# Layer norm, windowed attention, ternary feed-forward and residual on eight cores

A Trainium2 kernel in raw Bass for eight cores, and a series of changes to it. Each change is traced through the code, then its result is given.

Each of eight cores takes 4096 tokens with a halo as 33 tiles of 128 rows. `stats`, `rstd` and `normalise` apply the layer norm, and the tiles are transposed into three `xnt` regions, by the tensor engine at first and by DMA inside the step loop. `q_job` and `k_job` project blocks of up to four windows of 122 queries, and `v_job` one window at a time, through three PSUM banks of `p_p`, and `scores`, `mask_max`, `exps`, `weights` and `att_v` form the windowed attention. `f_proj` and `o_proj` accumulate the ternary feed-forward and the output projection in `p_f`, and `out_add` adds them to `xr`, which holds the residual and the bias row. `Queues` gives every engine one instruction list; `do` and `dma` count semaphore increments, and `need` appends a wait for a recorded count.

## The reference

~~~python
import numpy as np
import jax
import jax.numpy as jnp
def _softmax(x, axis=-1):
    return jax.nn.softmax(x, axis=axis)
def _gelu(x):
    return jax.nn.gelu(x, approximate=True)
def _silu(x):
    return jax.nn.silu(x)
def _sigmoid(x):
    return jax.nn.sigmoid(x)
def _layernorm(x, axis=-1, eps=1e-5):
    m = jnp.mean(x, axis=axis, keepdims=True)
    v = jnp.var(x, axis=axis, keepdims=True)
    return (x - m) / jnp.sqrt(v + eps)
def _scatter_add(tgt, idx, src, axis=0):
    return tgt.at[idx].add(src)
def _segment_sum(src, seg, n):
    return jax.ops.segment_sum(src, seg, n)
kernel_name = 'mk_prb_d1_jaxref_1024_a4d800'
def setup_inputs(seed: int = 0):
    np.random.seed(seed)
    _w = jnp.asarray
    def _L0_attn_setup():
        import jax, jax.numpy as jnp
        import numpy as np
        B, S, H = (2, 8192, 1024)
        NUM_HEADS = 16
        HEAD_DIM = H // NUM_HEADS
        KERNEL = 7
        DILATION = 1
        SCALE = 1.0 / np.sqrt(HEAD_DIM)
        key = jax.random.key(seed)
        ks = jax.random.split(key, 9)
        init = 0.02
        return {'hidden_states': jax.random.normal(ks[0], (B, S, H), dtype=jnp.float32), 'w_q': jax.random.normal(ks[1], (H, H), dtype=jnp.float32) * init, 'b_q': jnp.zeros((H,), dtype=jnp.float32), 'w_k': jax.random.normal(ks[2], (H, H), dtype=jnp.float32) * init, 'b_k': jnp.zeros((H,), dtype=jnp.float32), 'w_v': jax.random.normal(ks[3], (H, H), dtype=jnp.float32) * init, 'b_v': jnp.zeros((H,), dtype=jnp.float32), 'w_o': jax.random.normal(ks[4], (H, H), dtype=jnp.float32) * init, 'b_o': jnp.zeros((H,), dtype=jnp.float32)}
    _L0_attn_in = _L0_attn_setup()
    def _L0_ffn_setup():
        import jax, jax.numpy as jnp
        import numpy as np
        EPS = 1e-05
        @jax.custom_vjp
        def ste_quantize(w):
            scale = jnp.maximum(jnp.mean(jnp.abs(w)), EPS)
            return jnp.clip(jnp.round(w / scale), -1.0, 1.0)
        def _ste_fwd(w):
            return (ste_quantize(w), None)
        def _ste_bwd(_, g):
            return (g,)
        ste_quantize.defvjp(_ste_fwd, _ste_bwd)
        key = jax.random.key(seed)
        k1, k2 = jax.random.split(key)
        x = jax.random.normal(k1, (8, 8192, 1024), dtype=jnp.float32)
        weight = jax.random.normal(k2, (1024, 1024), dtype=jnp.float32) * 0.02
        return {'x': x, 'weight': weight}
    _L0_ffn_in = _L0_ffn_setup()
    _d = {
        "L0_attn_hidden_states": _L0_attn_in["hidden_states"],
        "L0_attn_w_q": _L0_attn_in["w_q"],
        "L0_attn_b_q": _L0_attn_in["b_q"],
        "L0_attn_w_k": _L0_attn_in["w_k"],
        "L0_attn_b_k": _L0_attn_in["b_k"],
        "L0_attn_w_v": _L0_attn_in["w_v"],
        "L0_attn_b_v": _L0_attn_in["b_v"],
        "L0_attn_w_o": _L0_attn_in["w_o"],
        "L0_attn_b_o": _L0_attn_in["b_o"],
        "L0_ffn_weight": _L0_ffn_in["weight"],
    }
    _x0 = _d["L0_attn_hidden_states"]
    _d["L0_attn_hidden_states"] = jax.random.normal(jax.random.fold_in(jax.random.key(seed), 1), (2, 16384, 1024), dtype=_x0.dtype)
    del _x0
    return _d
def reference(L0_attn_hidden_states, L0_attn_w_q, L0_attn_b_q, L0_attn_w_k, L0_attn_b_k, L0_attn_w_v, L0_attn_b_v, L0_attn_w_o, L0_attn_b_o, L0_ffn_weight):
    def _L0_attn_ref(hidden_states, w_q, b_q, w_k, b_k, w_v, b_v, w_o, b_o):
        import jax, jax.numpy as jnp
        import numpy as np
        B, S, H = (2, 8192, 1024)
        NUM_HEADS = 16
        HEAD_DIM = H // NUM_HEADS
        KERNEL = 7
        DILATION = 1
        SCALE = 1.0 / np.sqrt(HEAD_DIM)
        b, s, h = hidden_states.shape
        q = hidden_states @ w_q + b_q
        k = hidden_states @ w_k + b_k
        v = hidden_states @ w_v + b_v
        q = q.reshape(b, s, NUM_HEADS, HEAD_DIM).transpose(0, 2, 1, 3)
        k = k.reshape(b, s, NUM_HEADS, HEAD_DIM).transpose(0, 2, 1, 3)
        v = v.reshape(b, s, NUM_HEADS, HEAD_DIM).transpose(0, 2, 1, 3)
        offsets = (jnp.arange(KERNEL) - KERNEL // 2) * DILATION
        idx = jnp.arange(s)[:, None] + offsets[None, :]
        valid = (idx >= 0) & (idx < s)
        idx_c = jnp.clip(idx, 0, s - 1)
        k_win = k[:, :, idx_c, :]
        v_win = v[:, :, idx_c, :]
        scores = jnp.einsum('bhsd,bhskd->bhsk', q, k_win) * SCALE
        scores = jnp.where(valid[None, None], scores, -jnp.inf)
        attn = jax.nn.softmax(scores, axis=-1)
        out = jnp.einsum('bhsk,bhskd->bhsd', attn, v_win)
        out = out.transpose(0, 2, 1, 3).reshape(b, s, h)
        return out @ w_o + b_o
    def _L0_ffn_ref(x, weight):
        import jax, jax.numpy as jnp
        import numpy as np
        EPS = 1e-05
        @jax.custom_vjp
        def ste_quantize(w):
            scale = jnp.maximum(jnp.mean(jnp.abs(w)), EPS)
            return jnp.clip(jnp.round(w / scale), -1.0, 1.0)
        def _ste_fwd(w):
            return (ste_quantize(w), None)
        def _ste_bwd(_, g):
            return (g,)
        ste_quantize.defvjp(_ste_fwd, _ste_bwd)
        w_ternary = ste_quantize(weight)
        scale = jnp.maximum(jnp.mean(jnp.abs(weight)), EPS)
        return jnp.einsum('bsi,oi->bso', x, w_ternary * scale)
    x = L0_attn_hidden_states
    xn = _layernorm(x, axis=-1)
    x = x + _L0_attn_ref(xn, L0_attn_w_q, L0_attn_b_q, L0_attn_w_k, L0_attn_b_k, L0_attn_w_v, L0_attn_b_v, L0_attn_w_o, L0_attn_b_o) + _L0_ffn_ref(xn, L0_ffn_weight)
    return x
~~~

## The kernel

This version passes the check below.

~~~python
import contextlib
import ml_dtypes
import numpy as np
import concourse.bass as bass
import concourse.mybir as mybir
from concourse.bass_utils import run_bass_kernel_spmd
F32 = mybir.dt.float32
BF16 = mybir.dt.bfloat16
AF = mybir.ActivationFunctionType
ALU = mybir.AluOpType
AX = mybir.AxisListType
H = 1024
NH = 16
NC = 8
OWN = 4096
TQ = 122
KW = 128
NW = 34
BW = 4
NB = (NW + BW - 1) // BW
BQ = BW * TQ
BK = BQ + KW - TQ
NL = 33
NO = OWN // KW
RT = 5
RC = RT * KW
AR = 2 * KW
ROWS = NL * KW
NEG = -1.0e30
def nwin(b):
    return min(BW, NW - BW * b)
def own_rows(i):
    return min(TQ, OWN - TQ * i)
def first_tile(b):
    return BQ * b // KW
def last_tile(b):
    return (TQ * (BW * b + nwin(b)) + KW - TQ - 1) // KW
def out_block(t):
    return min(b for b in range(NB) if first_tile(b) <= t and t + 1 <= last_tile(b))
def out_step(t):
    return (KW * t + KW - 1) // TQ
class Queues:
    def __init__(self):
        self.items = {e: [] for e in ("sync", "gpsimd", "tensor", "vector", "scalar")}
        self.count = {}
        self.point = {}
        self.seen = {e: {} for e in self.items}
    def do(self, eng, f, key=None):
        sem = None
        if key is not None:
            sem = eng
            self.count[sem] = self.count.get(sem, 0) + 1
            self.point[key] = (sem, self.count[sem])
        self.items[eng].append((f, sem, 1))
    def dma(self, eng, slot, f, key):
        self.count[slot] = self.count.get(slot, 0) + 16
        self.point[key] = (slot, self.count[slot])
        self.items[eng].append((f, slot, 16))
    def need(self, eng, *keys):
        for key in keys:
            sem, value = self.point[key]
            if self.seen[eng].get(sem, 0) < value:
                self.seen[eng][sem] = value
                self.items[eng].append((None, sem, value))
def build_program():
    nc = bass.Bass("TRN2", target_bir_lowering=False)
    x_h = nc.dram_tensor("x", [ROWS, H], F32, kind="ExternalInput").ap()
    w_h = {n: nc.dram_tensor(n, [H, H], F32, kind="ExternalInput").ap()
           for n in ("wq", "wk", "wv", "wo", "wft")}
    bias_h = nc.dram_tensor("bias", [128, 24], F32, kind="ExternalInput").ap()
    bo_h = nc.dram_tensor("bo", [128, H], F32, kind="ExternalInput").ap()
    id_h = nc.dram_tensor("idm", [128, 128], BF16, kind="ExternalInput").ap()
    mk_h = nc.dram_tensor("mk", [128, 3 * KW], F32, kind="ExternalInput").ap()
    out_h = nc.dram_tensor("out", [OWN, H], F32, kind="ExternalOutput").ap()
    q = Queues()
    NX, NR, NP = 3, 4, 3
    tile_of = {out_step(t): t for t in range(NO)}
    slots = (["cm", "cb", "ci", "bo"] + [f"{n}{k}" for n in ("wq", "wk", "wv", "wo") for k in range(2)] + [f"x{k}" for k in range(5)] + [f"r{k}" for k in range(NR)]
             + [f"o{k}" for k in range(NR)] + [f"t{k}{j}" for k in range(3) for j in range(RT)] + [f"te{k}" for k in range(2)]
             + [f"f{k}" for k in range(8)])
    with contextlib.ExitStack() as st:
        def sb(name, cols, dt):
            return st.enter_context(nc.sbuf_tensor(name, [128, cols], dt))
        def ps(name, cols=1024, dt=F32):
            return st.enter_context(nc.psum_tensor(name, [128, cols], dt))
        w_b = {n: sb(n + "_b", 8 * H, BF16) for n in ("wq", "wk", "wv", "wo", "wft")}
        xnt = [sb(f"xnt{k}", 8 * RC, BF16) for k in range(3)]
        qt = [sb(f"qt{k}", 8 * BQ + 8, BF16) for k in range(2)]
        kt = [sb(f"kt{k}", 8 * BK, BF16) for k in range(2)]
        v_sb = [sb(f"v{k}", H, BF16) for k in range(2)]
        x_sb = [sb(f"x{k}", H, F32) for k in range(NX)]
        xn = [sb(f"xn{k}", H, BF16) for k in range(2)]
        sm = [sb(f"sm{k}", 8 * KW, F32) for k in range(2)]
        en = [sb(f"en{k}", 8 * KW, BF16) for k in range(2)]
        et2 = sb("et", 2 * H, BF16)
        et = [et2[:, H * k:H * k + H] for k in range(2)]
        idm = sb("idm_sb", 128, BF16)
        att = sb("att", 8 * AR, BF16)
        xr = [sb(f"xr{k}", H, F32) for k in range(NR)]
        brow = sb("brow", H, F32)
        mk = sb("mk_sb", 3 * KW, F32)
        bias = sb("bias_sb", 24, F32)
        bq8 = sb("bq8", 8, F32)
        bvb = sb("bvb", 8 * 128, BF16)
        ones = sb("ones", 128, F32)
        cst = sb("cst", 4, F32)
        bst = [sb(f"bst{k}", 12, F32) for k in range(2)]
        mv = [sb(f"mv{k}", 4, F32) for k in range(2)]
        nmx = [sb(f"nmx{k}", 8, F32) for k in range(2)]
        den = [sb(f"den{k}", 8, F32) for k in range(2)]
        rec = [sb(f"rec{k}", 8, F32) for k in range(2)]
        wab = sb("wab", 16, F32)
        p_p, p_s, p_f = ps("p_p", 512 * NP), ps("p_s"), ps("p_f")
        p_a = ps("p_a", 512)
        p_t = p_a[:, :].bitcast(BF16)
        wf32 = ([xr[k][:, :] for k in range(NR)]
                + [xnt[2][:, 2 * H * k:2 * H * k + 2 * H].bitcast(F32) for k in range(2)]
                + [et2[:, :].bitcast(F32), att[:, :].bitcast(F32)])
        sems = {n: st.enter_context(nc.semaphore("s_" + n))
                for n in ["sync", "gpsimd", "tensor", "vector", "scalar"] + slots}
        block = st.enter_context(nc.Block())
        def rows_of(b, c, row, n):
            lo = c * RC + row - KW * first_tile(b)
            return xnt[b % 3][:, lo:lo + n]
        def weight_load(n, half):
            cols = slice(512 * half, 512 * half + 512)
            for k in range(2):
                q.dma("gpsimd", f"{n}{half}", lambda e, k=k: e.dma_start(
                    w_b[n][:, 4 * k * H:(4 * k + 4) * H].rearrange("p (c n) -> p c n", c=4, n=H)[:, :, cols],
                    w_h[n][512 * k:512 * k + 512, cols].rearrange("(c p) n -> p c n", c=4, p=128)),
                    ("w", n, half))
        def constant_load():
            q.dma("sync", "cb", lambda e: e.dma_start(bias[:, :], bias_h[:, :]), "bias")
            q.dma("sync", "cm", lambda e: e.dma_start(mk[:, :], mk_h[:, :]), "mk")
        def consts():
            q.do("vector", lambda e: e.memset(ones[:, :], 1.0))
            q.do("vector", lambda e: e.memset(cst[:, 0:1], 1e-5))
            for k in range(2):
                q.do("vector", lambda e, k=k: e.memset(en[k][:, :], 0.0), "en0")
            for k in range(2):
                q.do("vector", lambda e, k=k: e.memset(qt[k][:, 8 * BQ:8 * BQ + 8], 0.0), "qt0")
            q.do("vector", lambda e: e.memset(cst[:, 1:2], -0.5), "cst")
        def bias_forms():
            q.need("vector", "bias")
            q.do("vector", lambda e: e.tensor_scalar_mul(bq8[:, :], bias[:, 0:8], 0.125), "bq8")
            q.do("vector", lambda e: e.tensor_copy(
                bvb[:, :].rearrange("p (c n) -> p c n", c=8, n=128),
                bias[:, 16:24][:, :, None].broadcast_to([128, 8, 128])), "bvb")
        def x_at(r):
            return {3: sm[0], 4: sm[1]}.get(r, x_sb[r % NX])
        def x_load(r):
            if r >= 5:
                q.need("sync", ("xn", {6: 0, 7: 1}.get(r, r - NX)))
            q.dma("sync", f"x{r % 5}", lambda e: e.dma_start(
                x_at(r)[:, :], x_h[KW * r:KW * r + KW, :]), ("x", r))
        def stats(r):
            xs, bs, m = x_at(r), bst[r % 2], mv[r % 2]
            q.need("vector", ("x", r), "cst")
            for k in range(2):
                q.do("vector", lambda e, k=k: e.bn_stats(
                    bs[:, 6 * k:6 * k + 6], xs[:, 512 * k:512 * k + 512]), ("bst", r, k))
            q.need("vector", ("bst", r, 1))
            if r >= 2:
                q.need("vector", ("xn", r - 2))
            q.do("vector", lambda e: e.bn_aggr(m[:, 0:2], bs[:, 0:12]), ("mv", r))
        def rstd(r):
            m = mv[r % 2]
            q.need("scalar", ("mv", r))
            q.do("scalar", lambda e: e.activation(
                m[:, 2:3], m[:, 1:2], AF.Ln, bias=cst[:, 0:1]), ("ln", r))
            q.need("scalar", ("ln", r))
            q.do("scalar", lambda e: e.activation(
                m[:, 3:4], m[:, 2:3], AF.Exp, scale=cst[:, 1:2]), ("rstd", r))
        def normalise(r):
            xs, m, xo = x_at(r), mv[r % 2], xn[r % 2]
            q.need("vector", ("rstd", r))
            if r >= 2:
                q.need("vector", *xn_read[r - 2])
            q.do("vector", lambda e: e.tensor_scalar(
                xo[:, :], xs[:, :], m[:, 0:1], m[:, 3:4], ALU.subtract, ALU.mult), ("xn", r))
        xn_read = {r: [] for r in range(NL)}
        def region_free(eng, b):
            if b == 2:
                q.need(eng, ("ternk", 4), ("ternk", 5))
            if b >= 3:
                t = max(t for t in range(NO) if out_block(t) == b - 3)
                q.need(eng, ("f", t), ("v", BW * (b - 3) + BW - 1), ("qk", b - 3))
        def region_at(b, r):
            lo = KW * (r - first_tile(b))
            return xnt[b % 3][:, :].rearrange("p (c n) -> p c n", c=8, n=RC)[:, :, lo:lo + KW]
        def xn_by_dma(b, r):
            q.need("sync", ("xn", r))
            region_free("sync", b)
            q.dma("sync", f"t{b % 3}{r - first_tile(b)}", lambda e: e.dma_start_transpose(region_at(b, r), xn[r % 2][:, :]),
                  ("xnt", b, r))
            xn_read[r].append(("xnt", b, r))
        t_last = []
        def xn_by_pe(r, *blocks):
            q.need("tensor", ("xn", r), "idm")
            if t_last:
                q.need("tensor", t_last[-1])
            for c in range(8):
                q.do("tensor", lambda e, c=c: e.transpose(
                    p_t[:, KW * c:KW * c + KW], xn[r % 2][:, 128 * c:128 * c + 128], idm[:, :]),
                    ("txn", r) if c == 7 else None)
            xn_read[r].append(("txn", r))
            for b in blocks:
                q.need("scalar", ("txn", r))
                q.do("scalar", lambda e, b=b: e.copy(
                    region_at(b, r), p_t.rearrange("p (c n) -> p c n", c=8, n=KW)), ("xnt", b, r))
                t_last.append(("xnt", b, r))
        jobs = [0]
        def next_bank():
            n = jobs[0]
            jobs[0] += 1
            if n >= NP:
                q.need("tensor", ("pev", n - NP))
            return n, p_p[:, 512 * (n % NP):512 * (n % NP) + 512]
        def tiles_of(b):
            return range(first_tile(b), last_tile(b) + 1)
        def q_job(b, c):
            n, bank = next_bank()
            m = TQ * nwin(b)
            q.need("tensor", ("w", "wq", c // 4), *[("xnt", b, r) for r in tiles_of(b)])
            for k in range(8):
                q.do("tensor", lambda e, k=k: e.matmul(
                    bank[:, 0:m],
                    w_b["wq"][:, k * H + 128 * c:k * H + 128 * c + 128],
                    rows_of(b, k, BQ * b + 3, m),
                    start=(k == 0), stop=(k == 7)), ("pj", n) if k == 7 else None)
            q.need("scalar", ("pj", n), "bq8")
            if b >= 2:
                q.need("scalar", ("s", BW * (b - 2) + BW - 1, 1))
            q.do("scalar", lambda e: e.activation(
                qt[b % 2][:, c * BQ:c * BQ + m], bank[:, 0:m], AF.Identity,
                bias=bq8[:, c:c + 1], scale=0.125), ("pev", n))
            q.point[("q", b, c)] = q.point[("pev", n)]
        def k_job(b, c, by="vector"):
            n, bank = next_bank()
            m = TQ * nwin(b) + KW - TQ
            q.need("tensor", ("w", "wk", c // 4), *[("xnt", b, r) for r in tiles_of(b)])
            for k in range(8):
                q.do("tensor", lambda e, k=k: e.matmul(
                    bank[:, 0:m],
                    w_b["wk"][:, k * H + 128 * c:k * H + 128 * c + 128],
                    rows_of(b, k, BQ * b, m),
                    start=(k == 0), stop=(k == 7)), ("pj", n) if k == 7 else None)
            q.point[("qk", b)] = q.point[("pj", n)]
            q.need(by, ("pj", n), "bias")
            if b >= 2:
                q.need(by, ("s", BW * (b - 2) + BW - 1, 1))
            to = kt[b % 2][:, c * BK:c * BK + m]
            if by == "vector":
                q.do("vector", lambda e: e.tensor_scalar(
                    to, bank[:, 0:m], bias[:, 8 + c:9 + c], None, ALU.add), ("pev", n))
            else:
                q.do("scalar", lambda e: e.activation(
                    to, bank[:, 0:m], AF.Identity, bias=bias[:, 8 + c:9 + c]), ("pev", n))
            q.point[("k", b, c)] = q.point[("pev", n)]
        v_open = {}
        def v_job(i, jh):
            b, w = divmod(i, BW)
            n, bank = next_bank()
            q.need("tensor", ("w", "wv", jh), *[("xnt", b, r) for r in tiles_of(b)])
            for k in range(8):
                q.do("tensor", lambda e, k=k: e.matmul(
                    bank, rows_of(b, k, TQ * i, KW),
                    w_b["wv"][:, k * H + 512 * jh:k * H + 512 * jh + 512],
                    start=(k == 0), stop=(k == 7)), ("pj", n) if k == 7 else None)
            if jh == 1:
                q.point[("v", i)] = q.point[("pj", n)]
            v_open[(i, jh)] = (n, bank)
        def v_evict(i, jh):
            n, bank = v_open.pop((i, jh))
            q.need("scalar", ("pj", n))
            if i >= 2:
                q.need("scalar", ("av", i - 2, 1))
            q.do("scalar", lambda e: e.copy(v_sb[i % 2][:, 512 * jh:512 * jh + 512], bank), ("pev", n))
            q.point[("vsb", i, jh)] = q.point[("pev", n)]
        def scores(i, hf):
            b, w = divmod(i, BW)
            q.need("tensor", "qt0")
            for c in range(4 * hf, 4 * hf + 4):
                q.need("tensor", ("q", b, min(c + 1, 7)), ("k", b, c))
            if i >= 1 or hf:
                q.need("tensor", ("sadd", i, 0) if hf else ("sadd", i - 1, 1))
            for c in range(4 * hf, 4 * hf + 4):
                for par in range(2):
                    col = 512 * par + KW * (c % 4)
                    rows = slice(64 * par, 64 * par + 64)
                    q.do("tensor", lambda e, c=c, col=col, rows=rows: e.matmul(
                        p_s[:, col:col + KW],
                        qt[b % 2][rows, c * BQ + w * TQ:c * BQ + w * TQ + KW],
                        kt[b % 2][rows, c * BK + w * TQ:c * BK + w * TQ + KW],
                        start=True, stop=True),
                        ("s", i, hf) if (c % 4 == 3 and par == 1) else None)
        def heads(t, n=TQ):
            return t[0:n, :].rearrange("p (h n) -> p h n", h=8, n=KW)
        def mask_max(i, hf):
            mt = 0 if i == 0 else (2 if i == NW - 1 else 1)
            q.need("vector", ("s", i, hf), "mk")
            if i >= 1:
                q.need("vector", ("en", i - 1, hf))
            q.do("vector", lambda e: e.tensor_tensor(
                heads(sm[hf]), heads(p_s),
                mk[0:TQ, KW * mt:KW * mt + KW][:, None, :].broadcast_to([TQ, 8, KW]),
                ALU.add), ("sadd", i, hf))
            q.need("vector", ("sadd", i, hf))
            if i >= 1:
                q.need("vector", ("exp", i - 1, hf))
            q.do("vector", lambda e: e.tensor_reduce(
                nmx[hf][0:TQ, :], heads(sm[hf]), AX.X, ALU.max, negate=True), ("nmx", i, hf))
        def exps(i, hf, of=range(8)):
            q.need("scalar", ("nmx", i, hf))
            if i >= 1:
                q.need("scalar", ("rec", i - 1, hf))
            for h in of:
                q.do("scalar", lambda e, h=h: e.activation(
                    sm[hf][0:TQ, KW * h:KW * h + KW], sm[hf][0:TQ, KW * h:KW * h + KW], AF.Exp,
                    bias=nmx[hf][0:TQ, h:h + 1], accum_out=den[hf][0:TQ, h:h + 1]),
                    ("exp", i, hf) if h == 7 else None)
        def weights(i, hf):
            q.need("vector", ("exp", i, hf))
            q.do("vector", lambda e: e.reciprocal(rec[hf][0:TQ, :], den[hf][0:TQ, :]), ("rec", i, hf))
            q.need("vector", ("rec", i, hf))
            if i >= 1:
                q.need("vector", ("et", i - 1, hf))
            else:
                q.need("vector", "en0")
            q.do("vector", lambda e: e.tensor_tensor(
                heads(en[hf]), heads(sm[hf]),
                rec[hf][0:TQ, :][:, :, None].broadcast_to([TQ, 8, KW]), ALU.mult), ("en", i, hf))
        def e_transpose(i, hf):
            q.need("sync", ("en", i, hf), ("av", i - 1, hf) if i >= 1 else ("ternk", 6))
            q.dma("sync", f"te{hf}", lambda e: e.dma_start_transpose(
                et[hf].rearrange("p (h n) -> p h n", h=8, n=KW), en[hf][:, :]), ("et", i, hf))
        def att_v(i, hf):
            q.need("tensor", ("et", i, hf), ("vsb", i, hf))
            if i >= 1 or hf:
                q.need("tensor", ("att", i, 0) if hf else ("att", i - 1, 1))
            for c in range(4):
                for par in range(2):
                    col, h = TQ * c, 4 * par + c
                    q.do("tensor", lambda e, c=4 * hf + c, par=par, col=col, h=h: e.matmul(
                        p_a[64 * par:64 * par + 64, col:col + TQ],
                        v_sb[i % 2][:, 128 * c + 64 * par:128 * c + 64 * par + 64],
                        et[hf][:, KW * h:KW * h + TQ],
                        start=True, stop=True), ("av", i, hf) if (c == 3 and par == 1) else None)
        def att_evict(i, hf):
            n = own_rows(i)
            q.need("scalar", ("av", i, hf))
            if i == 0:
                q.need("scalar", ("ternk", 7))
            if TQ * i + n > AR:
                q.need("scalar", ("o", (TQ * i + n - 1 - AR) // KW))
            done = 0
            while done < n:
                at = (TQ * i + done) % AR
                m = min(n - done, AR - at)
                q.do("scalar", lambda e, done=done, at=at, m=m: e.copy(
                    att[:, :].rearrange("p (c n) -> p c n", c=8, n=AR)[:, 4 * hf:4 * hf + 4, at:at + m],
                    p_a[:, 0:4 * TQ].rearrange("p (c n) -> p c n", c=4, n=TQ)[:, :, done:done + m]),
                    ("att", i, hf))
                done += m
        def f_proj(t):
            b = out_block(t)
            q.need("tensor", "wft", *[("xnt", b, r) for r in (t, t + 1)])
            if t >= 1:
                q.need("tensor", ("out", t - 1))
            for k in range(8):
                for jh in range(2):
                    q.do("tensor", lambda e, k=k, jh=jh: e.matmul(
                        p_f[:, 512 * jh:512 * jh + 512], rows_of(b, k, KW * t + 3, KW),
                        w_b["wft"][:, k * H + 512 * jh:k * H + 512 * jh + 512],
                        start=(k == 0), stop=False), ("f", t) if (k == 7 and jh == 1) else None)
        def o_proj(t):
            i = out_step(t)
            q.need("tensor", ("w", "wo", 0), ("w", "wo", 1), ("att", i, 0))
            for k in range(8):
                if k == 4:
                    q.need("tensor", ("att", i, 1))
                lo = k * AR + KW * t % AR
                for jh in range(2):
                    q.do("tensor", lambda e, k=k, jh=jh, lo=lo: e.matmul(
                        p_f[:, 512 * jh:512 * jh + 512], att[:, lo:lo + KW],
                        w_b["wo"][:, k * H + 512 * jh:k * H + 512 * jh + 512],
                        start=False, stop=(k == 7)), ("o", t) if (k == 7 and jh == 1) else None)
        def xr_load(t):
            q.need("sync", ("st", t - NR) if t >= NR else ("ternk", t))
            q.dma("sync", f"r{t % NR}", lambda e: e.dma_start(
                xr[t % NR][:, :], x_h[3 + KW * t:3 + KW * t + KW, :]), ("xr", t))
        def xr_bias(t):
            q.need("gpsimd", ("xr", t), "brow")
            q.do("gpsimd", lambda e: e.tensor_tensor(
                xr[t % NR][:, :], xr[t % NR][:, :], brow[:, :], ALU.add), ("xrb", t))
        def out_add(t):
            q.need("vector", ("o", t), ("xrb", t))
            q.do("vector", lambda e: e.tensor_tensor(
                xr[t % NR][:, :], p_f[:, :], xr[t % NR][:, :], ALU.add), ("out", t))
        def store(t):
            q.need("sync", ("out", t))
            q.dma("sync", f"o{t % NR}", lambda e: e.dma_start(
                out_h[KW * t:KW * t + KW, :], xr[t % NR][:, :]), ("st", t))
        def wf_load(k):
            q.dma("sync", f"f{k}", lambda e: e.dma_start(
                wf32[k], w_h["wft"][128 * k:128 * k + 128, :]), ("wf", k))
        def wf_abs(k, by):
            q.need(by, ("wf", k))
            if by == "vector":
                q.do("vector", lambda e: e.tensor_reduce(
                    wab[:, k:k + 1], wf32[k], AX.X, ALU.add, apply_absolute_value=True), ("wabs", k))
            else:
                q.do("scalar", lambda e: e.activation(
                    w_b["wft"][:, k * H:(k + 1) * H], wf32[k], AF.Abs, accum_out=wab[:, k:k + 1]),
                    ("wabs", k))
        def wf_scale():
            q.need("vector", *[("wabs", k) for k in range(8)])
            q.do("vector", lambda e: e.tensor_reduce(
                wab[:, 8:9], wab[:, 0:8], AX.X, ALU.add), "wsum")
            q.need("tensor", "wsum")
            q.do("tensor", lambda e: e.matmul(
                p_f[:, 0:1], ones[:, :], wab[:, 8:9], start=True, stop=True), "wtot")
            q.need("vector", "wtot")
            q.do("vector", lambda e: e.tensor_scalar(
                wab[:, 9:10], p_f[:, 0:1], 1.0 / (H * H), 1e-5, ALU.mult, ALU.max), "wscale")
            q.need("vector", "wscale")
            q.do("vector", lambda e: e.tensor_scalar_mul(wab[:, 10:11], wab[:, 9:10], 0.5))
            q.do("vector", lambda e: e.tensor_scalar_mul(wab[:, 11:12], wab[:, 9:10], -0.5), "wthr")
        def wf_tern(j, k):
            up = w_b["wft"][:, k * H:(k + 1) * H]
            dn = brow[:, 512 * (j % 2):512 * (j % 2) + 512].bitcast(BF16)
            q.need("vector", "wthr")
            if j >= 2:
                q.need("vector", ("tern", j - 2))
            q.do("vector", lambda e: e.tensor_scalar(
                up, wf32[k], wab[:, 10:11], wab[:, 9:10], ALU.is_gt, ALU.mult))
            q.do("vector", lambda e: e.tensor_scalar(
                dn, wf32[k], wab[:, 11:12], wab[:, 9:10], ALU.is_lt, ALU.mult), ("wdn", k))
            q.need("vector", ("wdn", k))
            q.do("vector", lambda e: e.tensor_tensor(up, up, dn, ALU.subtract), ("tern", j))
            q.point["wft"] = q.point[("ternk", k)] = q.point[("tern", j)]
        def bias_half(jh):
            n, bank = next_bank()
            q.need("tensor", ("w", "wo", jh), "bvb")
            for k in range(8):
                q.do("tensor", lambda e, k=k: e.matmul(
                    bank, bvb[:, 128 * k:128 * k + 128],
                    w_b["wo"][:, k * H + 512 * jh:k * H + 512 * jh + 512],
                    start=(k == 0), stop=(k == 7)), ("pj", n) if k == 7 else None)
            q.need("vector", ("pj", n), "bo")
            q.do("vector", lambda e: e.tensor_tensor(
                brow[:, 512 * jh:512 * jh + 512], bank, brow[:, 512 * jh:512 * jh + 512],
                ALU.add), ("pev", n))
            q.point["brow"] = q.point[("pev", n)]
        def bias_row():
            bias_half(0)
            bias_half(1)
        x_load(0)
        q.dma("sync", "ci", lambda e: e.dma_start(idm[:, :], id_h[:, :]), "idm")
        for r in (1, 2, 3):
            x_load(r)
        constant_load()
        q.need("gpsimd", ("x", 2))
        weight_load("wq", 0)
        weight_load("wq", 1)
        q.need("sync", ("w", "wq", 0))
        x_load(4)
        consts()
        stats(0)
        rstd(0)
        for r in range(1, 4):
            stats(r)
            normalise(r - 1)
            rstd(r)
            xn_by_pe(r - 1, 0)
        bias_forms()
        normalise(3)
        for r in (5, 6, 7):
            x_load(r)
        q.need("gpsimd", ("x", 6))
        weight_load("wk", 0)
        weight_load("wk", 1)
        xn_by_pe(3, 0, 1)
        for c in range(6):
            q_job(0, c)
        for r in range(4, 8):
            stats(r)
            rstd(r)
            normalise(r)
            xn_by_pe(r, 1)
            if r in (5, 6):
                q_job(0, r + 1)
        q.need("sync", ("w", "wk", 0))
        for k in range(8):
            wf_load(k)
        q.need("gpsimd", ("wf", 5))
        weight_load("wv", 0)
        weight_load("wv", 1)
        weight_load("wo", 0)
        weight_load("wo", 1)
        for r in range(8, 8 + NX):
            x_load(r)
        for c in range(8):
            q_job(1, c)
        for c in range(8):
            k_job(0, c)
            wf_abs(c, "scalar")
        scores(0, 0)
        mask_max(0, 0)
        scores(0, 1)
        mask_max(0, 1)
        wf_scale()
        terns = list(enumerate((6, 7, 4, 5, 0, 1, 2, 3)))
        for c in range(8):
            k_job(1, c, "scalar")
            if c >= 1:
                exps(0, (c - 1) // 4, range(2 * ((c - 1) % 4), 2 * ((c - 1) % 4) + 2))
            if c == 4:
                for j, k in terns[:2]:
                    wf_tern(j, k)
                weights(0, 0)
        exps(0, 1, range(6, 8))
        for j, k in terns[2:4]:
            wf_tern(j, k)
        weights(0, 1)
        v_job(0, 0)
        v_evict(0, 0)
        v_job(0, 1)
        v_evict(0, 1)
        e_transpose(0, 0)
        e_transpose(0, 1)
        def stats_of_step(s):
            b = 2 + s // BW
            r = first_tile(b) + 1 + s % BW if b < NB else NL
            return r if b < NB and r <= last_tile(b) else None
        def late_terns():
            for j, k in terns[4:]:
                wf_tern(j, k)
            q.need("sync", "wft")
            q.dma("sync", "bo", lambda e: e.dma_start(brow[:, :], bo_h[:, :]), "bo")
            xr_load(0)
            xr_load(1)
        for s in range(NW):
            b, w = divmod(s, BW)
            n = s + 1
            t, before = tile_of.get(s), tile_of.get(s - 1)
            r, after = stats_of_step(s), stats_of_step(s + 1)
            qk = b >= 1 and b + 1 < NB
            if before is not None:
                out_add(before)
                store(before)
            if s == 0:
                stats(r)
                rstd(r)
            if r is not None:
                normalise(r)
                if w == 0:
                    xn_by_dma(b + 2, r - 1)
                xn_by_dma(b + 2, r)
                if r + NX < NL:
                    x_load(r + NX)
            if t is not None and t + 2 < NO:
                xr_load(t + 2)
            if t is not None and t >= 1:
                xr_bias(t)
            if qk:
                for c in (2 * w, 2 * w + 1):
                    q_job(b + 1, c)
                    k_job(b + 1, c)
            if n < NW:
                scores(n, 0)
                mask_max(n, 0)
                v_job(n, 0)
                v_evict(n, 0)
                exps(n, 0)
                v_job(n, 1)
                v_evict(n, 1)
                scores(n, 1)
                mask_max(n, 1)
            if after is not None:
                stats(after)
            if n < NW:
                weights(n, 0)
            if s == 0:
                late_terns()
            att_v(s, 0)
            att_evict(s, 0)
            if n < NW:
                e_transpose(n, 0)
            if t is not None:
                f_proj(t)
            if n < NW:
                exps(n, 1, range(4))
            att_v(s, 1)
            att_evict(s, 1)
            if n < NW:
                exps(n, 1, range(4, 8))
            if after is not None:
                rstd(after)
            if n < NW:
                weights(n, 1)
                e_transpose(n, 1)
            if t == 0:
                bias_row()
                xr_bias(0)
            if t is not None:
                o_proj(t)
        out_add(NO - 1)
        store(NO - 1)
        for t in range(NO - NR, NO):
            q.need("sync", ("st", t))
        def run(e, items):
            for f, sem, n in items:
                if f is None:
                    e.wait_ge(sems[sem], n)
                elif sem is None:
                    f(e)
                else:
                    f(e).then_inc(sems[sem], n)
        @block.sync
        def _(e):
            run(e, q.items["sync"])
        @block.gpsimd
        def _(e):
            run(e, q.items["gpsimd"])
        @block.tensor
        def _(e):
            run(e, q.items["tensor"])
        @block.vector
        def _(e):
            run(e, q.items["vector"])
        @block.scalar
        def _(e):
            run(e, q.items["scalar"])
    return nc
def make_masks(core):
    t = np.arange(128)[:, None]
    j = np.arange(KW)[None, :]
    band = (j >= t) & (j <= t + 6)
    m = np.stack([band, band, band])
    half = NC // 2
    if core % half == 0:
        m[0][:, :3] = False
    if core % half == half - 1:
        m[2][:, OWN + 3 - TQ * (NW - 1):] = False
    add = np.where(m, np.float32(0.0), np.float32(NEG)).astype(np.float32)
    return np.ascontiguousarray(add.transpose(1, 0, 2).reshape(128, 3 * KW))
def kernel(L0_attn_hidden_states, L0_attn_w_q, L0_attn_b_q, L0_attn_w_k, L0_attn_b_k,
           L0_attn_w_v, L0_attn_b_v, L0_attn_w_o, L0_attn_b_o, L0_ffn_weight):
    x = np.ascontiguousarray(np.asarray(L0_attn_hidden_states, dtype=np.float32).reshape(-1, H))
    n_tok = x.shape[0]
    assert n_tok == NC * OWN
    xp = np.concatenate([np.zeros((3, H), np.float32), x,
                         np.zeros((ROWS - OWN - 3, H), np.float32)], axis=0)
    def vec(b):
        return np.asarray(b, np.float32).reshape(8, 128).T
    shared = {
        "wq": np.ascontiguousarray(L0_attn_w_q, dtype=np.float32),
        "wk": np.ascontiguousarray(L0_attn_w_k, dtype=np.float32),
        "wv": np.ascontiguousarray(L0_attn_w_v, dtype=np.float32),
        "wo": np.ascontiguousarray(L0_attn_w_o, dtype=np.float32),
        "wft": np.ascontiguousarray(np.asarray(L0_ffn_weight, np.float32).T),
        "bias": np.ascontiguousarray(np.concatenate(
            [vec(L0_attn_b_q), vec(L0_attn_b_k), vec(L0_attn_b_v)], axis=1)),
        "bo": np.ascontiguousarray(np.broadcast_to(
            np.asarray(L0_attn_b_o, np.float32).reshape(1, H), (128, H))),
    }
    nc = build_program()
    in_maps = []
    for c in range(NC):
        in_maps.append({**shared, "idm": np.eye(128).astype(ml_dtypes.bfloat16), "x": np.ascontiguousarray(xp[c * OWN:c * OWN + ROWS]),
                        "mk": make_masks(c)})
    res = run_bass_kernel_spmd(nc, in_maps, core_ids=list(range(NC)))
    out = np.concatenate([r["out"] for r in res.results], axis=0)
    return out.reshape(2, n_tok // 2, H).astype(np.float32)
~~~

## The check

Each version is built for the chip and then run in the instruction-level simulator with its race detector on. The run must end, and the outputs must be finite and agree with the reference within bounds. A version can fail by a data race (a PSUM bank conflict among them), a semaphore race, a deadlock, NaN or inf, wrong values, a read of memory that it has not written, or a refusal by the build. The simulator fills memory that was never written with NaN and refuses most reads of bytes that still belong to an earlier tile.

## Change 1, to the kernel above

~~~diff
--- before.py
+++ after.py
@@ -481,15 +481,16 @@
         weight_load("wk", 0)
         weight_load("wk", 1)
         xn_by_pe(3, 0, 1)
-        for c in range(6):
+        for c in range(8):
             q_job(0, c)
-        for r in range(4, 8):
-            stats(r)
-            rstd(r)
-            normalise(r)
-            xn_by_pe(r, 1)
-            if r in (5, 6):
-                q_job(0, r + 1)
+            if c in (3, 5, 6, 7):
+                r = {3: 4, 5: 5, 6: 6, 7: 7}[c]
+                stats(r)
+                rstd(r)
+                normalise(r)
+                if r >= 5:
+                    xn_by_pe(r - 1, 1)
+        xn_by_pe(7, 1)
         q.need("sync", ("w", "wk", 0))
         for k in range(8):
             wf_load(k)
~~~

The eight `q_job(0, c)` calls now form one loop that also carries `stats`, `rstd` and `normalise` for tiles 4 to 7, and each `xn_by_pe` is issued one tile later. Two things are to be checked: whether `xn_read[r - 2]` already holds its entry when `normalise(r)` is issued, and whether the new order of waits on the tensor, scalar and vector queues contains no cycle.

`normalise(r)` waits on `*xn_read[r - 2]`, a list that `xn_by_pe` fills when it is called. For tiles 4 and 5 the entries `("txn", 2)` and `("txn", 3)` come from calls ahead of the loop. At `c = 5`, `xn_by_pe(4, 1)` adds `("txn", 4)`, which `normalise(6)` finds at `c = 6`. There `xn_by_pe(5, 1)` adds `("txn", 5)`, which `normalise(7)` finds at `c = 7`. Each rewrite of `xn[r % 2]` therefore waits for the transposes that read it.

`need` takes its count from `self.point[key]`, which an earlier `do` or `dma` set, so every wait names increments appended before it. The tensor queue now holds `q_job(0, 5)`, tile 4, `q_job(0, 6)`, tile 5, `q_job(0, 7)`, tiles 6 and 7. Tile 4 needs `("xn", 4)`, hence `rstd(4)`, which stands on the scalar queue behind the eviction of `q_job(0, 3)`, whose matmuls precede tile 4's transposes. With all waits pointing backwards in append order, the earliest unfinished item can always run, and no circle forms.

Verdict: it passes the check.

Result: the version passed the check.

## Change 2, to the kernel above

~~~diff
--- before.py
+++ after.py
@@ -76,7 +76,7 @@
     NX, NR, NP = 3, 4, 3
     tile_of = {out_step(t): t for t in range(NO)}
     slots = (["cm", "cb", "ci", "bo"] + [f"{n}{k}" for n in ("wq", "wk", "wv", "wo") for k in range(2)] + [f"x{k}" for k in range(5)] + [f"r{k}" for k in range(NR)]
-             + [f"o{k}" for k in range(NR)] + [f"t{k}{j}" for k in range(3) for j in range(RT)] + [f"te{k}" for k in range(2)]
+             + [f"o{k}" for k in range(NR)] + [f"tx{k}" for k in range(2)] + [f"te{k}" for k in range(2)]
              + [f"f{k}" for k in range(8)])
     with contextlib.ExitStack() as st:
         def sb(name, cols, dt):
@@ -191,7 +191,7 @@
         def xn_by_dma(b, r):
             q.need("sync", ("xn", r))
             region_free("sync", b)
-            q.dma("sync", f"t{b % 3}{r - first_tile(b)}", lambda e: e.dma_start_transpose(region_at(b, r), xn[r % 2][:, :]),
+            q.dma("sync", f"tx{r % 2}", lambda e: e.dma_start_transpose(region_at(b, r), xn[r % 2][:, :]),
                   ("xnt", b, r))
             xn_read[r].append(("xnt", b, r))
         t_last = []
~~~

The semaphores of the transposing loads in `xn_by_dma`, one per region and tile slot before, become two, `tx0` and `tx1`, chosen by the parity of `r`. Two things are to be checked: whether a wait separates every two transposes that count on the same `tx` semaphore, and whether each wait on `("xnt", b, r)` can be met only once that transpose's own data has landed.

On `tx1`, `xn_by_dma(2, 7)`, `(2, 9)` and `(2, 11)` raise the count to 16, 32 and 48 at steps 0, 1 and 3. At step 4, where `w == 0`, `xn_by_dma(3, 11)` raises it to 64. The first two gaps hold a wait: `normalise(9)` needs `("xnt", 2, 7)`, and `normalise(11)` needs `("xnt", 2, 9)`. The third pair reads the same tile, so its `("xn", 11)` is already met. `region_free` asks for `("f", 2)`, `("v", 3)` and `("qk", 0)`, which read region 0, and the sync waits in between, such as `("en", 4, 1)` and `("out", 2)`, rest on regions 0 and 1. Both transposes can be in flight together.

At step 4 `q_job(2, 0)` makes the tensor engine wait for `("xnt", 2, 11)`, that is `tx1` at 48. The Trainium skill, "DMA: Bandwidth & Descriptors", states that a DMA's engines add to the semaphore independently, so a second DMA's early increments can fill the count. The wait can pass on increments from `(3, 11)`, while `rows_of(2, ...)` still reads unlanded columns of `xnt[2]`.

Verdict: it fails with a semaphore race.

Result: the version failed with a semaphore race.

~~~text
SemaphoreRace: SP (I-128) increments semaphore 131:s_tx1 from 48 to 64 and is not ordered after PE (I-1313)'s wait for it >= 48, which can be met by SP (I-116) (incremented it to 48) and also by this update: on hardware the wait may pass after either.
~~~

## Change 3, to the kernel above

~~~diff
--- before.py
+++ after.py
@@ -357,34 +357,43 @@
             while done < n:
                 at = (TQ * i + done) % AR
                 m = min(n - done, AR - at)
-                q.do("scalar", lambda e, done=done, at=at, m=m: e.copy(
+                q.do("scalar", lambda e, done=done, at=at, m=m: e.activation(
                     att[:, :].rearrange("p (c n) -> p c n", c=8, n=AR)[:, 4 * hf:4 * hf + 4, at:at + m],
-                    p_a[:, 0:4 * TQ].rearrange("p (c n) -> p c n", c=4, n=TQ)[:, :, done:done + m]),
-                    ("att", i, hf))
+                    p_a[:, 0:4 * TQ].rearrange("p (c n) -> p c n", c=4, n=TQ)[:, :, done:done + m],
+                    AF.Copy, scale=wab[:, 13:14]), ("att", i, hf))
                 done += m
+        def p_out(t):
+            return p_s if t == NO - 1 else p_f
         def f_proj(t):
             b = out_block(t)
+            acc = p_out(t)
             q.need("tensor", "wft", *[("xnt", b, r) for r in (t, t + 1)])
-            if t >= 1:
+            if t == NO - 1:
+                q.need("tensor", ("sadd", NW - 1, 1))
+            elif t >= 1:
                 q.need("tensor", ("out", t - 1))
             for k in range(8):
                 for jh in range(2):
                     q.do("tensor", lambda e, k=k, jh=jh: e.matmul(
-                        p_f[:, 512 * jh:512 * jh + 512], rows_of(b, k, KW * t + 3, KW),
+                        acc[:, 512 * jh:512 * jh + 512], rows_of(b, k, KW * t + 3, KW),
                         w_b["wft"][:, k * H + 512 * jh:k * H + 512 * jh + 512],
                         start=(k == 0), stop=False), ("f", t) if (k == 7 and jh == 1) else None)
         def o_proj(t):
             i = out_step(t)
+            acc = p_out(t)
             q.need("tensor", ("w", "wo", 0), ("w", "wo", 1), ("att", i, 0))
-            for k in range(8):
-                if k == 4:
+            order = [(k, jh) for k in range(8) for jh in range(2)]
+            if t == NO - 1:
+                order = [(k, jh) for kh in range(2) for jh in range(2) for k in range(4 * kh, 4 * kh + 4)]
+            for k, jh in order:
+                if (k, jh) == (4, 0):
                     q.need("tensor", ("att", i, 1))
                 lo = k * AR + KW * t % AR
-                for jh in range(2):
-                    q.do("tensor", lambda e, k=k, jh=jh, lo=lo: e.matmul(
-                        p_f[:, 512 * jh:512 * jh + 512], att[:, lo:lo + KW],
-                        w_b["wo"][:, k * H + 512 * jh:k * H + 512 * jh + 512],
-                        start=False, stop=(k == 7)), ("o", t) if (k == 7 and jh == 1) else None)
+                q.do("tensor", lambda e, k=k, jh=jh, lo=lo: e.matmul(
+                    acc[:, 512 * jh:512 * jh + 512], att[:, lo:lo + KW],
+                    w_b["wo"][:, k * H + 512 * jh:k * H + 512 * jh + 512],
+                    start=False, stop=(k == 7)), ("oh", t, jh) if k == 7 else None)
+            q.point[("o", t)] = q.point[("oh", t, 1)]
         def xr_load(t):
             q.need("sync", ("st", t - NR) if t >= NR else ("ternk", t))
             q.dma("sync", f"r{t % NR}", lambda e: e.dma_start(
~~~

`att_evict` now scales by `wab[:, 13:14]`, and the last output tile's `f_proj` and `o_proj` accumulate in `p_s` through `p_out`, with the last `o_proj` reordered. Two things are to be checked: whether `wab[:, 13:14]` is written before `att_evict` reads it, and whether `out_add` reads, for every `t`, the buffer in which `p_out(t)` placed the sums.

`wab` has 16 columns. `wf_abs` fills columns 0 to 7 through `accum_out=wab[:, k:k + 1]`, and `wf_scale` writes `wab[:, 8:9]`, `wab[:, 9:10]`, `wab[:, 10:11]` and `wab[:, 11:12]`. At step 0 `att_evict(0, 0)` waits on `("av", 0, 0)` and `("ternk", 7)`, which places it behind `wf_scale`, whose highest column is 11. Its `scale=wab[:, 13:14]` then reads one value per partition from a column outside those written. This first eviction reads memory that holds no value.

`out_add(t)` reads `p_f[:, :]` for every `t`, while `p_out(31)` is `p_s`. `out_step(31)` is 4095 // 122 = 33, so `f_proj(31)` and `o_proj(31)` fill `p_s` in the last step. `out_add(31)` then adds what `p_f` still holds, the sums of output tile 30. That is a second fault, of values. It lies after the step loop, whose steps run from 0 to 33, and the eviction stands in step 0, so the unwritten column is met first.

Verdict: it reads memory that it has not written, or goes out of bounds.

Result: the version read memory that it had not written, or went out of bounds.

~~~text
RuntimeError: Attempt to read data for sbuf tensor wab (id: 53) accessed memory that's uninitialized
~~~

## Change 4, on top of change 1

~~~diff
--- before.py
+++ after.py
@@ -357,10 +357,10 @@
             while done < n:
                 at = (TQ * i + done) % AR
                 m = min(n - done, AR - at)
-                q.do("scalar", lambda e, done=done, at=at, m=m: e.copy(
+                q.do("scalar", lambda e, done=done, at=at, m=m: e.activation(
                     att[:, :].rearrange("p (c n) -> p c n", c=8, n=AR)[:, 4 * hf:4 * hf + 4, at:at + m],
-                    p_a[:, 0:4 * TQ].rearrange("p (c n) -> p c n", c=4, n=TQ)[:, :, done:done + m]),
-                    ("att", i, hf))
+                    p_a[:, 0:4 * TQ].rearrange("p (c n) -> p c n", c=4, n=TQ)[:, :, done:done + m],
+                    AF.Copy, scale=wab[:, 13:14]), ("att", i, hf))
                 done += m
         def f_proj(t):
             b = out_block(t)
@@ -395,8 +395,9 @@
                 xr[t % NR][:, :], xr[t % NR][:, :], brow[:, :], ALU.add), ("xrb", t))
         def out_add(t):
             q.need("vector", ("o", t), ("xrb", t))
-            q.do("vector", lambda e: e.tensor_tensor(
-                xr[t % NR][:, :], p_f[:, :], xr[t % NR][:, :], ALU.add), ("out", t))
+            q.do("vector", lambda e: e.scalar_tensor_tensor(
+                xr[t % NR][:, :], p_f[:, :], wab[:, 12:13], xr[t % NR][:, :], ALU.mult, ALU.add),
+                ("out", t))
         def store(t):
             q.need("sync", ("out", t))
             q.dma("sync", f"o{t % NR}", lambda e: e.dma_start(
@@ -424,6 +425,9 @@
             q.do("vector", lambda e: e.tensor_scalar(
                 wab[:, 9:10], p_f[:, 0:1], 1.0 / (H * H), 1e-5, ALU.mult, ALU.max), "wscale")
             q.need("vector", "wscale")
+            q.do("vector", lambda e: e.tensor_scalar_mul(wab[:, 12:13], wab[:, 9:10], -1.0), "wneg")
+            q.need("vector", "wneg")
+            q.do("vector", lambda e: e.reciprocal(wab[:, 13:14], wab[:, 12:13]))
             q.do("vector", lambda e: e.tensor_scalar_mul(wab[:, 10:11], wab[:, 9:10], 0.5))
             q.do("vector", lambda e: e.tensor_scalar_mul(wab[:, 11:12], wab[:, 9:10], -0.5), "wthr")
         def wf_tern(j, k):
@@ -433,11 +437,10 @@
             if j >= 2:
                 q.need("vector", ("tern", j - 2))
             q.do("vector", lambda e: e.tensor_scalar(
-                up, wf32[k], wab[:, 10:11], wab[:, 9:10], ALU.is_gt, ALU.mult))
-            q.do("vector", lambda e: e.tensor_scalar(
-                dn, wf32[k], wab[:, 11:12], wab[:, 9:10], ALU.is_lt, ALU.mult), ("wdn", k))
-            q.need("vector", ("wdn", k))
-            q.do("vector", lambda e: e.tensor_tensor(up, up, dn, ALU.subtract), ("tern", j))
+                dn, wf32[k], wab[:, 10:11], None, ALU.is_gt), ("wup", k))
+            q.need("vector", ("wup", k))
+            q.do("vector", lambda e: e.scalar_tensor_tensor(
+                up, wf32[k], wab[:, 11:12], dn, ALU.is_lt, ALU.subtract), ("tern", j))
             q.point["wft"] = q.point[("ternk", k)] = q.point[("tern", j)]
         def bias_half(jh):
             n, bank = next_bank()
@@ -501,28 +504,32 @@
         weight_load("wo", 1)
         for r in range(8, 8 + NX):
             x_load(r)
+        for k in range(8):
+            wf_abs(k, "vector")
+        terns = list(enumerate((6, 7, 4, 5, 0, 1, 2, 3)))
+        def some_terns(lo, hi):
+            for j, k in terns[lo:hi]:
+                wf_tern(j, k)
         for c in range(8):
             q_job(1, c)
         for c in range(8):
-            k_job(0, c)
-            wf_abs(c, "scalar")
+            k_job(0, c, "scalar")
+            if c == 6:
+                wf_scale()
+                some_terns(0, 2)
         scores(0, 0)
         mask_max(0, 0)
+        k_job(1, 0, "scalar")
         scores(0, 1)
         mask_max(0, 1)
-        wf_scale()
-        terns = list(enumerate((6, 7, 4, 5, 0, 1, 2, 3)))
-        for c in range(8):
+        some_terns(2, 4)
+        for c in range(1, 8):
             k_job(1, c, "scalar")
-            if c >= 1:
-                exps(0, (c - 1) // 4, range(2 * ((c - 1) % 4), 2 * ((c - 1) % 4) + 2))
+            exps(0, (c - 1) // 4, range(2 * ((c - 1) % 4), 2 * ((c - 1) % 4) + 2))
             if c == 4:
-                for j, k in terns[:2]:
-                    wf_tern(j, k)
                 weights(0, 0)
+                some_terns(4, 6)
         exps(0, 1, range(6, 8))
-        for j, k in terns[2:4]:
-            wf_tern(j, k)
         weights(0, 1)
         v_job(0, 0)
         v_evict(0, 0)
@@ -535,8 +542,7 @@
             r = first_tile(b) + 1 + s % BW if b < NB else NL
             return r if b < NB and r <= last_tile(b) else None
         def late_terns():
-            for j, k in terns[4:]:
-                wf_tern(j, k)
+            some_terns(6, 8)
             q.need("sync", "wft")
             q.dma("sync", "bo", lambda e: e.dma_start(brow[:, :], bo_h[:, :]), "bo")
             xr_load(0)
~~~

The ternary weights become unscaled differences of comparisons, `att_evict` and `out_add` apply factors from `wab` columns 13 and 12, and the absolute sums, `wf_scale` and ternary steps move earlier. Two things are to be checked: whether the signs and scales of both products in `p_f` come out right after `out_add`, and whether the scalar engine's wait on `("ternk", 7)` covers the unkeyed `reciprocal` into `wab[:, 13:14]`.

Let s be `wab[:, 9:10]` and T the ternary matrix. `wf_scale` puts -s in column 12 and -1/s in column 13; the `ALU.max` with 1e-5 keeps s above zero. `wf_tern` writes `dn` = [w > s/2], then `up` = [w < -s/2] - `dn`, which is -T. With A the attention values, `att_evict` stores -A/s, so `p_f` collects -xn·T - A·wo/s. `out_add` multiplies by -s and adds `xr`, giving s·xn·T + A·wo + `xr`. The bias row enters through `xr` and stays unscaled, so both products are right.

The `reciprocal` follows the wait on `"wneg"`. Behind it come the writes of columns 10 and 11, the second keyed `"wthr"`, and `wf_tern` opens with `q.need("vector", "wthr")`. In `terns`, `j = 1` has `k = 7`, so `("ternk", 7)` is counted after that wait. The Trainium skill, "PSUM — Partial Sum Buffer", states that VectorE's queue is strict FIFO. `att_evict(0, 0)` waits on `("ternk", 7)`, which covers column 13, and later evictions follow on the scalar queue.

Verdict: it passes the check.

Result: the version passed the check.

## Change 5, on top of change 4

~~~diff
--- before.py
+++ after.py
@@ -437,10 +437,11 @@
             if j >= 2:
                 q.need("vector", ("tern", j - 2))
             q.do("vector", lambda e: e.tensor_scalar(
-                dn, wf32[k], wab[:, 10:11], None, ALU.is_gt), ("wup", k))
-            q.need("vector", ("wup", k))
-            q.do("vector", lambda e: e.scalar_tensor_tensor(
-                up, wf32[k], wab[:, 11:12], dn, ALU.is_lt, ALU.subtract), ("tern", j))
+                up, wf32[k], wab[:, 10:11], wab[:, 9:10], ALU.is_gt, ALU.mult))
+            q.do("vector", lambda e: e.tensor_scalar(
+                dn, wf32[k], wab[:, 11:12], wab[:, 9:10], ALU.is_lt, ALU.mult), ("wdn", k))
+            q.need("vector", ("wdn", k))
+            q.do("vector", lambda e: e.tensor_tensor(up, up, dn, ALU.subtract), ("tern", j))
             q.point["wft"] = q.point[("ternk", k)] = q.point[("tern", j)]
         def bias_half(jh):
             n, bank = next_bank()
~~~

`wf_tern` returns to two scaled comparisons, into `up` and `dn`, followed by `up` minus `dn`, while the rest of the code stays. Two things are to be checked: whether the sign and scale of the weights now in `w_b["wft"]` agree with the factors applied in `att_evict` and `out_add`, and whether the wait on `("wdn", k)` also covers the unkeyed write of `up`.

Let s be `wab[:, 9:10]` and T the ternary matrix. `wf_tern` now writes `up` = s·[w > s/2] and `dn` = s·[w < -s/2], so `up` minus `dn` is +s·T. In the version it starts from, `wab[:, 13:14]` holds -1/s and `wab[:, 12:13]` holds -s, and both factors stay in use. With A the attention values, `p_f` collects s·xn·T - A·wo/s. `out_add` multiplies the whole sum by -s, giving -s²·xn·T + A·wo. The attention term is right; the feed-forward term carries an extra factor of -s. The weights are normal times 0.02, so s is about 0.016. The term, whose proper size is about 0.016·sqrt(1024·0.69) = 0.42 per element beside a unit-variance input, is reversed and almost lost.

The write of `up` is followed by the write of `dn`, keyed `("wdn", k)`, and the subtraction waits on that key. The Trainium skill, "VectorE: DVE Perf Modes", states that a semaphore or one intervening op removes a stale read. `up` has both, so this place holds, and the output differs in value alone.

Verdict: it gives wrong values.

Result: the version gave wrong values.

~~~text
output 0 (2, 16384, 1024): relative error 3.961e-01 (under 2e-2 is asked for); farthest at (0, 968, 968): -1.2959797382354736 for 11.31744384765625
~~~
